# A change to a kernel

A Trainium2 kernel in Tile for eight cores. Each change is traced through the code before it is run; then its result is given, and at the end why.

## The inputs

From the reference program:

~~~python
kernel_name = 'mk_adaln_d2_jaxref_r8_f9ac0c'
~~~

The reference program's inputs, by name, type and shape, before any split over the cores:

~~~text
L0_attn_J: bfloat16 [4, 1024, 128]
L0_attn_W_Q: bfloat16 [128, 128]
L0_attn_W_K: bfloat16 [128, 128]
L0_attn_gamma: bfloat16 [128]
L0_attn_beta: bfloat16 [128]
L0_ffn_gate_w: bfloat16 [8, 128]
L0_ffn_gate_b: bfloat16 [8]
L0_ffn_w1: bfloat16 [8, 128, 512]
L0_ffn_b1: bfloat16 [8, 512]
L0_ffn_w2: bfloat16 [8, 512, 128]
L0_ffn_b2: bfloat16 [8, 128]
L0_c: bfloat16 [4, 128]
L0_wmod: bfloat16 [128, 768]
L1_attn_W_emb: bfloat16 [2048, 128]
L1_attn_W_anchor: bfloat16 [64, 64]
L1_attn_W_out: bfloat16 [128, 1024]
L1_attn_b_out: bfloat16 [128]
L1_ffn_w1_w: bfloat16 [512, 128]
L1_ffn_w1_s: bfloat16 [512]
L1_ffn_w2_w: bfloat16 [512, 128]
L1_ffn_w2_s: bfloat16 [512]
L1_ffn_h1_w: bfloat16 [512, 512]
L1_ffn_h1_s: bfloat16 [512]
L1_ffn_h2_w: bfloat16 [512, 512]
L1_ffn_h2_s: bfloat16 [512]
L1_ffn_w3_w: bfloat16 [128, 512]
L1_ffn_w3_s: bfloat16 [128]
L1_c: bfloat16 [4, 128]
L1_wmod: bfloat16 [128, 768]
~~~

## The kernel

This version passes the check below.

~~~python
import math
from contextlib import ExitStack
import concourse.bass as bass
import concourse.tile as tile
from concourse import mybir
from concourse.libnrt import PhysicalAddress, get_dma_mask_from_physical, logical_to_physical_core_id
from concourse.masks import make_identity
F32 = mybir.dt.float32
BF16 = mybir.dt.bfloat16
ALU = mybir.AluOpType
ACTF = mybir.ActivationFunctionType
AX = mybir.AxisListType
EPS = 1e-5
GROUP = [list(range(8))]
DEL = 0.125
CST = 1.0 / (128.0 * DEL)
def input_shard_spec():
    ab = ("core_a", "core_b")
    return {
        "L0_attn_J": (ab, "hbm", None),
        "L0_c": (ab, None),
        "L1_c": (ab, None),
    }
def kernel(tc: tile.TileContext, ins: dict, outs: list) -> None:
    nc = tc.nc
    with ExitStack() as es:
        es.enter_context(nc.allow_low_precision("bf16 activations"))
        es.enter_context(nc.allow_non_contiguous_dma("small loads"))
        cp = es.enter_context(tc.tile_pool(name="const", bufs=1))
        wp = es.enter_context(tc.tile_pool(name="work", bufs=1))
        sp = es.enter_context(tc.tile_pool(name="small", bufs=2))
        rp = es.enter_context(tc.tile_pool(name="rot", bufs=3))
        ps = es.enter_context(tc.tile_pool(name="psum", bufs=1, space=bass.MemoryType.PSUM))
        V, A, G, P = nc.vector, nc.scalar, nc.gpsimd, nc.tensor
        def py():
            return ps.tile([128, 512], F32, name="py", bufs=8)
        def pyb():
            return ps.tile([128, 1024], BF16, name="py", bufs=8)
        def sc_(a, b):
            return slice(a * b, a * b + b)
        J = ins["L0_attn_J"]
        crow = cp.tile([1, 2, 128], BF16, name="crow")
        wmod = [cp.tile([128, 768], BF16, name=f"wmod{l}") for l in range(2)]
        A.dma_start(out=crow[:, 0, :], in_=ins["L0_c"][:, :])
        A.dma_start(out=wmod[0][:], in_=ins["L0_wmod"][:, :])
        S_ = nc.sync
        x0 = wp.tile([128, 4, 128], BF16, name="x0")
        S_.dma_start(out=x0[:], in_=J[0, :, :].rearrange("(p t) d -> p t d", t=4))
        wq = cp.tile([128, 128], BF16, name="wq")
        wk = cp.tile([128, 128], BF16, name="wk")
        S_.dma_start(out=wq[:], in_=ins["L0_attn_W_Q"][:, :])
        S_.dma_start(out=wk[:], in_=ins["L0_attn_W_K"][:, :])
        stageA = cp.tile([42, 128], BF16, name="stageA")
        stageB = cp.tile([18, 128], BF16, name="stageB")
        row = lambda k: ins[k][:].rearrange("(c p) -> c p", p=128)
        S_.dma_start(out=stageA[0:1, :], in_=row("L0_attn_gamma"))
        S_.dma_start(out=stageA[1:2, :], in_=row("L0_attn_beta"))
        S_.dma_start(out=crow[:, 1, :], in_=ins["L1_c"][:, :])
        S_.dma_start(out=stageA[2:10, :], in_=ins["L0_ffn_gate_w"][:, :])
        S_.dma_start(out=stageA[10:42, :], in_=ins["L0_ffn_b1"][:, :].rearrange("e (c p) -> (e c) p", p=128))
        S_.dma_start(out=wmod[1][:], in_=ins["L1_wmod"][:, :])
        wanc = cp.tile([64, 64], BF16, name="wanc")
        S_.dma_start(out=wanc[:], in_=ins["L1_attn_W_anchor"][:, :])
        gbr = cp.tile([1, 8], BF16, name="gbr")
        S_.dma_start(out=gbr[:], in_=ins["L0_ffn_gate_b"][:].rearrange("(o d) -> o d", o=1))
        wemb = cp.tile([128, 16, 128], BF16, name="wemb")
        wembr = ins["L1_attn_W_emb"][:, :].rearrange("(k p) c -> p k c", p=128)
        wout = cp.tile([128, 1024], BF16, name="wout")
        W1 = cp.tile([128, 8, 512], BF16, name="W1")
        W2 = cp.tile([128, 8, 4, 128], BF16, name="W2")
        fw = cp.tile([128, 2, 4, 128], BF16, name="fw")
        fh = cp.tile([128, 2, 4, 512], BF16, name="fh")
        fw3 = cp.tile([128, 512], BF16, name="fw3")
        b2 = cp.tile([8, 128], BF16, name="b2")
        S_.dma_start(out=b2[:], in_=ins["L0_ffn_b2"][:, :])
        def load_bulk():
            G.memset(wemb[0:1, 0, 0:2], 0.0)
            S_.dma_start(out=wemb[:, 0:8, :], in_=wembr[:, 0:8, :])
            S_.dma_start(out=wout[:], in_=ins["L1_attn_W_out"][:, :])
            S_.dma_start(out=wemb[:, 8:16, :], in_=wembr[:, 8:16, :])
            for e in range(0, 8, 4):
                S_.dma_start(out=W1[:, e : e + 4, :], in_=ins["L0_ffn_w1"][e : e + 4, :, :].rearrange("e d h -> d e h"))
            S_.dma_start(out=stageB[0:1, :], in_=row("L1_attn_b_out"))
            S_.dma_start(out=stageB[1:2, :], in_=row("L1_ffn_w3_s"))
            for i, k in enumerate(["w1_s", "w2_s", "h1_s", "h2_s"]):
                S_.dma_start(out=stageB[2 + 4 * i : 6 + 4 * i, :], in_=row("L1_ffn_" + k))
            for e in range(0, 8, 4):
                S_.dma_start(out=W2[:, e : e + 4, :, :].rearrange("p e c d -> p (e c) d"),
                             in_=ins["L0_ffn_w2"][e : e + 4, :, :].rearrange("e (c p) d -> p (e c) d", p=128))
            for i, k in enumerate(["w1_w", "w2_w"]):
                S_.dma_start(out=fw[:, i, :, :], in_=ins["L1_ffn_" + k][:, :].rearrange("(c p) i -> p c i", p=128))
            for i, k in enumerate(["h1_w", "h2_w"]):
                S_.dma_start(out=fh[:, i, :, :], in_=ins["L1_ffn_" + k][:, :].rearrange("(c p) i -> p c i", p=128))
            S_.dma_start(out=fw3[:], in_=ins["L1_ffn_w3_w"][:, :])
        ones = cp.tile([128, 512], BF16, name="ones")
        V.memset(ones[:], 1.0)
        one11 = cp.tile([1, 1], BF16, name="one11")
        V.memset(one11[:], 1.0)
        warm = cp.tile([1, 1], F32, name="warm")
        A.activation(warm[:], one11[:], ACTF.Gelu)
        ident = cp.tile([128, 128], BF16, name="ident")
        make_identity(nc, ident[:])
        mhalf = cp.tile([128, 8], F32, name="mhalf")
        G.memset(mhalf[:], -0.5)
        ebase = cp.tile([128, 4], F32, name="ebase")
        G.memset(ebase[:], math.e)
        cst_c = cp.tile([128, 1], BF16, name="cst_c")
        V.memset(cst_c[:], CST)
        wab = cp.tile([128, 128], BF16, name="wab")
        G.memset(wab[:], 0.0)
        nms = [cp.tile([128, 128], BF16, name=f"nm{t}") for t in range(4)]
        for t in range(4):
            G.memset(nms[t][:], 0.0)
        iota8 = cp.tile([128, 8], F32, name="iota8")
        G.iota(iota8[:], pattern=[[1, 8]], base=0, channel_multiplier=0, allow_small_or_imprecise_dtypes=True)
        sel = cp.tile([128, 16, 64], BF16, name="sel")
        Cm = cp.tile([128, 128], BF16, name="Cm")
        V.tensor_scalar(Cm[:], ident[:], 1.0, -1.0 / 128.0, ALU.mult, ALU.add)
        def heat(ap, n):
            for _ in range(n):
                P.matmul(ap, lhsT=ones[:, 0:128], rhs=ones[:], start=True, stop=True)
        def bt(ap, n):
            return ap.unsqueeze(1).to_broadcast([128, n, 128])
        def run(*lists):
            lists = [list(l) for l in lists]
            while any(lists):
                for l in lists:
                    if l:
                        l.pop(0)()
        def mods_pe(l):
            cl = py()
            P.matmul(cl[:, 6:7], lhsT=crow[:, l, :], rhs=one11[:], start=True, stop=True)
            th = sp.tile([128, 1], F32, name="th")
            A.activation(th[:], cl[:, 6:7], ACTF.Tanh, scale=0.5)
            scf = sp.tile([128, 1], F32, name="scf")
            sc = sp.tile([128, 2], BF16, name="sc")
            ops = [lambda: V.scalar_tensor_tensor(scf[:], in0=th[:], scalar=1.0, in1=cl[:, 6:7], op0=ALU.add, op1=ALU.mult),
                   lambda: V.tensor_copy(sc[:, 0:1], scf[:]),
                   lambda: V.tensor_tensor(sc[:, 1:2], scf[:], sc[:, 0:1], ALU.subtract)]
            return cl, sc, ops
        def mods_mm(l, cl, sc):
            for j in range(6):
                for s_ in range(2):
                    P.matmul(cl[:, j : j + 1], lhsT=wmod[l][:, sc_(j, 128)], rhs=sc[:, s_ : s_ + 1],
                             start=(s_ == 0), stop=(s_ == 1))
        def mods_cols(l, cl):
            mc = cp.tile([128, 6], F32, name=f"mc{l}")
            D = cp.tile([128, 2], F32, name=f"D{l}")
            o = cp.tile([128, 1], F32, name=f"o{l}")
            m = cp.tile([128, 128], BF16, name=f"MTa{l}")
            ops = [lambda: V.tensor_scalar(mc[:], cl[:, 0:6], 0.5, None, ALU.mult),
                   lambda: V.tensor_scalar(D[:], mc[:, 1::3], 1.0, None, ALU.add),
                   lambda: V.scalar_tensor_tensor(o[:], in0=D[:, 0:1], scalar=-DEL, in1=mc[:, 0:1], op0=ALU.mult,
                                                  op1=ALU.add),
                   lambda: V.tensor_scalar(o[:], o[:], CST, None, ALU.mult),
                   lambda: V.tensor_scalar(m[:], ident[:], D[:, 0:1], o[:], ALU.mult, ALU.add)]
            return mc, D, m, ops
        def clampg(mc, l):
            src = mc[:, 2::3]
            sg = sp.tile([128, 2], F32, name="sg")
            g = cp.tile([128, 2], F32, name=f"g{l}")
            ops = [lambda: V.tensor_scalar(sg[:], src, 0.0, 2.0, ALU.is_ge, ALU.mult),
                   lambda: V.tensor_scalar(sg[:], sg[:], -1.0, None, ALU.add),
                   lambda: V.tensor_tensor(g[:], src, sg[:], ALU.mult),
                   lambda: V.scalar_tensor_tensor(g[:], in0=g[:], scalar=0.25, in1=sg[:], op0=ALU.max, op1=ALU.mult)]
            return g, ops
        class LN:
            def __init__(self, T, name, src):
                t_ = lambda n, w: sp.tile([128] + w, F32, name=n + name, bufs=1)
                self.st, self.mv, self.ve, self.rs, self.nb = (t_("st_", [T, 6]), t_("mv_", [T, 2]), t_("ve_", [T]),
                                                               t_("rs_", [T]), t_("nb_", [T]))
                self.src = src
            def stats(self, a, b):
                bn = lambda t: lambda: V.bn_stats(self.st[:, t, :], self.src(t))
                ag = lambda t: lambda: V.bn_aggr(self.mv[:, t, :], self.st[:, t, :])
                def fin():
                    V.tensor_scalar(self.ve[:, a:b], self.mv[:, a:b, 1], EPS, None, ALU.add)
                    G.tensor_tensor(self.rs[:, a:b], self.ve[:, a:b], mhalf[:, 0 : b - a], ALU.pow)
                return [bn(t) for t in range(a, b)] + [ag(t) for t in range(a, b)] + [fin]
            def centre(self, out, t):
                V.tensor_scalar(out, self.src(t), self.mv[:, t, 0:1], None, ALU.subtract)
            def shifted(self, out, t):
                V.tensor_scalar(out, out, self.rs[:, t : t + 1], DEL, ALU.mult, ALU.add)
            def plain(self, out, t):
                V.tensor_scalar(out, self.src(t), self.mv[:, t, 0:1], self.rs[:, t : t + 1], ALU.subtract, ALU.mult)
        ET = mybir.EngineType
        order = ExitStack()
        order.enter_context(tc.manual_schedule(engines={ET.PE, ET.Activation, ET.DVE, ET.Pool, ET.SP}))
        cl0, sc0, ops = mods_pe(0)
        L0 = LN(4, "a", lambda t: x0[:, t, :])
        h0 = wp.tile([128, 4, 128], BF16, name="h0")
        hT_p, G_p = pyb(), py()
        hs = lambda f: [lambda t=t: f(h0[:, t, :], t) for t in range(4)]
        run(L0.stats(0, 4))
        run(ops, hs(L0.centre))
        mods_mm(0, cl0, sc0)
        BT_p = py()
        P.matmul(BT_p[:, 0:128], lhsT=wk[:], rhs=wq[:], start=True, stop=True)
        BT = wp.tile([128, 128], BF16, name="BT")
        A.copy(BT[:], BT_p[:, 0:128])
        mc0, D0, MTa0, ops = mods_cols(0, cl0)
        g0, ops2 = clampg(mc0, 0)
        run(ops, hs(L0.shifted))
        for t in range(4):
            P.matmul(G_p[:, 0:128], lhsT=h0[:, t, :], rhs=h0[:, t, :], start=(t == 0), stop=(t == 3))
        Gs = [wp.tile([128, 128], BF16, name=f"Gs{i}") for i in range(2)]
        V.tensor_copy(Gs[0][:], G_p[:, 0:128])
        def pair_swap(dsts, srcs):
            with tc.collective(replica_groups=GROUP, alternate_barrier_sems=True, shared_outs=[d[:] for d in dsts],
                               sems=len(dsts)) as cc:
                for arm in tc.SwitchCoreId([ET.Pool], n=128):
                    peer = PhysicalAddress.from_phys(logical_to_physical_core_id(arm.logical ^ 1, arm.node_id_4),
                                                     node_id=arm.node_id_4)
                    for q, (d, s_) in enumerate(zip(dsts, srcs)):
                        cc.remote_dma(d[:], s_[:], remote_sem=cc.sems[q], pid=peer.pnc, routing_id=peer.rid,
                                      dma_engine_mask=0xFFFF)
                for q, d in enumerate(dsts):
                    cc.wait_inc(cc.sems[q], 16, acquire=[d[:]])
        pair_swap(Gs[1:], Gs[:1])
        load_bulk()
        G.memset(sel[:], 1.0)
        G.affine_select(out=sel[:], in_=sel[:], pattern=[[1, 16], [0, 64]], compare_op=ALU.is_equal, fill=0.0,
                        base=0, channel_multiplier=-1)
        run(ops2)
        MmB = wp.tile([128, 256], BF16, name="MmB")
        Mm = MmB[:, 0:128]
        Z_p, Mm_p, CM_p, X_p, stT_p = py(), pyb(), py(), py(), pyb()
        P.matmul(Z_p[:, 0:128], lhsT=BT[:], rhs=MTa0[:], start=True, stop=True)
        Z2 = wp.tile([128, 128], BF16, name="Z2")
        A.copy(Z2[:], Z_p[:, 0:128])
        P.transpose(Mm_p[:, 0:128], MTa0[:], ident[:])
        A.copy(Mm, Mm_p[:, 0:128])
        P.transpose(stT_p[:, 0:42], stageA[:], ident[0:42, 0:42])
        for t in range(4):
            P.transpose(hT_p[:, sc_(t, 128)], h0[:, t, :], ident[:])
        P.matmul(X_p[:, 0:128], lhsT=MTa0[:], rhs=Z2[:], start=True, stop=True)
        X = wp.tile([128, 128], BF16, name="X")
        A.mul(X[:], X_p[:, 0:128], 1.0 / math.sqrt(128.0))
        h0T = wp.tile([128, 512], BF16, name="h0T")
        A.copy(h0T[:], hT_p[:, 0:512])
        P.matmul(CM_p[:, 0:128], lhsT=Cm[:], rhs=MTa0[:], start=True, stop=True)
        cols = cp.tile([128, 42], F32, name="cols")
        A.copy(cols[:], stT_p[:, 0:42])
        HX_p = py()
        P.matmul(HX_p[:], lhsT=X[:], rhs=h0T[:], start=True, stop=True)
        HXT = wp.tile([128, 512], BF16, name="HXT")
        A.copy(HXT[:], HX_p[:])
        CMT = wp.tile([128, 128], BF16, name="CMT")
        A.copy(CMT[:], CM_p[:, 0:128])
        gwT = cp.tile([128, 8], BF16, name="gwT")
        A.copy(gwT[:], stT_p[:, 2:10])
        gc = sp.tile([128, 2], F32, name="gc")
        dg0 = cp.tile([128, 3, 128], BF16, name="dg0")
        V.tensor_scalar(gc[:], cols[:, 0:2], g0[:, 0:1], None, ALU.mult)
        for i, s_ in enumerate((gc[:, 0:1], gc[:, 1:2], g0[:, 1:2])):
            V.tensor_scalar(dg0[:, i, :], ident[:], s_, None, ALU.mult)
        Jn, Jc = py(), py()
        def jpart(dst, lhs, rhs, first):
            for t in range(4):
                P.matmul(dst[:, sc_(t, 128)], lhsT=lhs[:, sc_(t, 128)], rhs=rhs, start=(first and t == 0),
                         stop=(not first and t == 3), skip_group_check=True)
        def gm(part):
            p = py()
            for q in range(2):
                P.matmul(p[:, 0:128], lhsT=Gs[q][:], rhs=MmB[:, part * 128 : part * 128 + 128], start=(q == 0), stop=(q == 1))
            return p
        jpart(Jn, h0T, Mm, True)
        cl1, sc1, ops = mods_pe(1)
        M2_p = py()
        P.matmul(M2_p[:, 0:128], lhsT=CMT[:], rhs=dg0[:, 0, :], start=True, stop=True)
        A.copy(MmB[:, 128:256], M2_p[:, 0:128])
        run(ops)
        GM_p = gm(0)
        GM = wp.tile([128, 128], BF16, name="GM")
        V.tensor_copy(GM[:], GM_p[:, 0:128])
        jpart(Jc, h0T, MmB[:, 128:256], True)
        jpart(Jn, HXT, GM[:], False)
        GMc_p = gm(1)
        GMc = wp.tile([128, 128], BF16, name="GMc")
        A.copy(GMc[:], GMc_p[:, 0:128])
        mods_mm(1, cl1, sc1)
        jpart(Jc, HXT, GMc[:], False)
        mc1, D1, MTa1, ops = mods_cols(1, cl1)
        g1, ops2 = clampg(mc1, 1)
        xf_p = py()
        P.matmul(xf_p[:], lhsT=ident[:], rhs=x0[:].rearrange("p t d -> p (t d)"), start=True, stop=False)
        P.matmul(xf_p[:], lhsT=ones[:, 0:128], rhs=bt(dg0[:, 1, :], 4), start=False, stop=True)
        xf = wp.tile([128, 512], F32, name="xf")
        A.copy(xf[:], xf_p[:])
        rw_p = py()
        P.matmul(rw_p[:, 0:128], lhsT=ones[:, 0:128], rhs=dg0[:, 2, :], start=True, stop=True)
        gb0h = cp.tile([128, 128], BF16, name="gb0h")
        A.copy(gb0h[:], rw_p[:, 0:128])
        dga1 = cp.tile([128, 128], BF16, name="dga1")
        Wc0 = cp.tile([128, 1024], BF16, name="Wc0")
        Wc = cp.tile([128, 1024], BF16, name="Wc")
        woT = cp.tile([128, 8, 128], BF16, name="woT")
        U0 = cp.tile([128, 16, 128], BF16, name="U0")
        U = cp.tile([128, 16, 128], BF16, name="U")
        def prep_wab():
            wa_p = pyb()
            P.transpose(wa_p[0:64, 0:64], wanc[:], ident[0:64, 0:64])
            P.transpose(wa_p[64:128, 64:128], wanc[:], ident[0:64, 0:64])
            A.mul(wab[0:64, 0:64], wa_p[0:64, 0:64], 0.125)
            A.mul(wab[64:128, 64:128], wa_p[64:128, 64:128], 0.125)
        def prep_wc0(i):
            u = py()
            for k in range(4):
                P.matmul(u[:, sc_(k, 128)], lhsT=wemb[:, i * 4 + k, :], rhs=wab[:], start=True, stop=True)
            A.copy(Wc0[:, sc_(i, 512)], u[:])
        def prep_wc(i):
            u = py()
            P.matmul(u[:], lhsT=MTa1[:], rhs=Wc0[:, sc_(i, 512)], start=True, stop=True)
            A.copy(Wc[:, sc_(i, 512)], u[:])
        def prep_wo(i):
            u = py()
            for k in range(4):
                P.matmul(u[:, sc_(k, 128)], lhsT=wout[:, sc_(i * 4 + k, 128)], rhs=dga1[:], start=True, stop=True)
            A.copy(woT[:, sc_(i, 4), :].rearrange("p k o -> p (k o)"), u[:])
        def prep_u0(i, q):
            u = py()
            for k in range(4):
                h = i * 8 + k * 2 + q
                r = sc_(q, 64)
                P.matmul(u[:, sc_(k, 128)], lhsT=wemb[r, 8 + h // 2, :], rhs=woT[r, h // 2, :], start=True, stop=True)
            A.copy(U0[:, i * 8 + q : i * 8 + q + 7 : 2, :], u[:].rearrange("p (k o) -> p k o", k=4))
        def prep_u(i):
            u = py()
            P.matmul(u[:], lhsT=MTa1[:], rhs=U0[:, sc_(i, 4), :].rearrange("p k o -> p (k o)"), start=True, stop=True)
            V.tensor_copy(U[:, sc_(i, 4), :].rearrange("p k o -> p (k o)"), u[:])
        Lb = LN(4, "b", lambda t: Jn[:, sc_(t, 128)])
        x1 = wp.tile([128, 4, 128], F32, name="x1")
        Lc = LN(4, "c", lambda t: x1[:, t, :])
        xn1 = wp.tile([128, 4, 128], BF16, name="xn1")
        h1T = wp.tile([128, 512], BF16, name="h1T")
        def resid(t):
            V.scalar_tensor_tensor(x1[:, t, :], in0=Jc[:, sc_(t, 128)], scalar=Lb.rs[:, t : t + 1], in1=xf[:, sc_(t, 128)],
                                   op0=ALU.mult, op1=ALU.add)
        dgs = cp.tile([128, 17, 128], BF16, name="dgs")
        bob = cp.tile([128, 128], BF16, name="bob")
        dg = lambda a, b: [lambda i=i: V.tensor_scalar(dgs[:, i, :], ident[:], colB[:, 2 + i : 3 + i], None, ALU.mult)
                           for i in range(a, b)]
        rs_ = lambda a, b: [lambda t=t: resid(t) for t in range(a, b)]
        prep_wab()
        stB_p = pyb()
        P.transpose(stB_p[:, 0:18], stageB[:], ident[0:18, 0:18])
        colB = cp.tile([128, 19], F32, name="colB")
        A.copy(colB[:, 0:18], stB_p[:, 0:18])
        dga = lambda: V.tensor_scalar(dga1[:], ident[:], g1[:, 0:1], None, ALU.mult)
        run(Lb.stats(0, 2))
        prep_wc0(0)
        prep_wc0(1)
        run(Lb.stats(2, 4), ops, ops2)
        dga()
        prep_wo(0)
        prep_wo(1)
        run([lambda: V.tensor_tensor(colB[:, 18:19], colB[:, 1:2], g1[:, 1:2], ALU.mult)])
        run(rs_(0, 2))
        run(Lc.stats(0, 2))
        prep_u0(0, 0)
        prep_u0(0, 1)
        run(rs_(2, 4))
        run(Lc.stats(2, 4))
        prep_u0(1, 0)
        prep_u0(1, 1)
        prep_wc(0)
        prep_wc(1)
        heat(py()[:], 6)
        run(dg(0, 2))
        tp = [pyb(), pyb()]
        for i in range(2):
            for t in (2 * i, 2 * i + 1):
                Lc.plain(xn1[:, t, :], t)
                P.transpose(tp[i][:, sc_(t % 2, 128)], xn1[:, t, :], ident[:])
            if i == 0:
                run(dg(2, 4))
        for i in range(2):
            V.tensor_scalar(h1T[:, sc_(i, 256)], tp[i][:, 0:256], D0[:, 1:2], mc0[:, 3:4], ALU.mult, ALU.add)
        W2s = cp.tile([128, 32, 128], BF16, name="W2s")
        def scale_w2(e):
            G.tensor_tensor(W2s[:, sc_(e, 4), :], W2[:, e, :, :], bt(gb0h[:], 4), ALU.mult)
        gss = [None] * 8
        def up(e, c):
            if c == 0:
                gss[e] = rp.tile([128, 4, 512], BF16, name="gs", bufs=4)
            u = py()
            P.matmul(u[:], lhsT=W1[:, e, sc_(c, 128)], rhs=h1T[:], start=True, stop=True)
            A.activation(gss[e][:, c, :], u[:], ACTF.Gelu, bias=cols[:, 10 + e * 4 + c : 11 + e * 4 + c])
        for c in range(4):
            up(0, c)
        scale_w2(0)
        scale_w2(1)
        g_p = py()
        for t in range(4):
            P.matmul(g_p[:, sc_(t, 8)], lhsT=h1T[:, sc_(t, 128)], rhs=gwT[:], start=True, stop=False)
            P.matmul(g_p[:, sc_(t, 8)], lhsT=ones[0:1, 0:128], rhs=gbr[:], start=False, stop=True)
        up(1, 0)
        g = sp.tile([128, 4, 8], F32, name="g")
        V.tensor_copy(g[:], g_p[:, 0:32].rearrange("p (t e) -> p t e", t=4))
        top = sp.tile([128, 4, 8], F32, name="top")
        idx = sp.tile([128, 4, 8], mybir.dt.uint32, name="idx")
        for t in range(4):
            V.max(top[:, t, :], g[:, t, :])
        dd = sp.tile([128, 4], F32, name="dd")
        V.tensor_tensor(dd[:], top[:, :, 1], top[:, :, 0], ALU.subtract)
        ex = sp.tile([128, 4], F32, name="ex")
        G.tensor_tensor(ex[:], ebase[:], dd[:], ALU.pow)
        for e in range(2, 8):
            scale_w2(e)
        G.tensor_copy(bob[:], colB[:, 0:1].to_broadcast([128, 128]))
        b2s = cp.tile([8, 128], BF16, name="b2s")
        V.tensor_tensor(b2s[:], b2[:], gb0h[0:8, :], ALU.mult)
        for t in range(4):
            V.max_index(idx[:, t, :], top[:, t, :], g[:, t, :])
        idf = sp.tile([128, 4, 8], F32, name="idf")
        V.tensor_copy(idf[:], idx[:])
        w01 = sp.tile([128, 4, 2], F32, name="w01")
        V.tensor_scalar(w01[:, :, 0], ex[:], 1.0, None, ALU.add)
        V.reciprocal(w01[:, :, 0], w01[:, :, 0])
        V.tensor_tensor(w01[:, :, 1], ex[:], w01[:, :, 0], ALU.mult)
        wt = wp.tile([128, 4, 8], F32, name="wt")
        wt2 = wp.tile([128, 4, 8], F32, name="wt2")
        for w_, j in ((wt, 0), (wt2, 1)):
            V.tensor_tensor(w_[:], iota8[:].unsqueeze(1).to_broadcast([128, 4, 8]),
                            idf[:, :, j : j + 1].to_broadcast([128, 4, 8]), ALU.is_equal)
            V.tensor_tensor(w_[:], w_[:], w01[:, :, j : j + 1].to_broadcast([128, 4, 8]), ALU.mult)
        V.tensor_tensor(wt[:], wt[:], wt2[:], ALU.add)
        wtb = wp.tile([128, 4, 8], BF16, name="wtb")
        V.tensor_copy(wtb[:], wt[:])
        x2 = wp.tile([128, 4, 128], F32, name="x2")
        Ld = LN(4, "d", lambda t: x2[:, t, :])
        def down_mm(e, y, ts):
            for t in ts:
                for c in range(4):
                    P.matmul(y[:, sc_(t, 128)], lhsT=gss[e][:, c, sc_(t, 128)], rhs=W2s[:, e * 4 + c, :],
                             start=(c == 0), stop=(c == 3))
        def down_acc(e, y, ts):
            for t in ts:
                V.scalar_tensor_tensor(x2[:, t, :], in0=y[:, sc_(t, 128)], scalar=wt[:, t, e : e + 1],
                                       in1=(x1 if e == 0 else x2)[:, t, :], op0=ALU.mult, op1=ALU.add)
        fwT = cp.tile([128, 2, 512], BF16, name="fwT")
        fhT = cp.tile([128, 2, 4, 512], BF16, name="fhT")
        fw3T = cp.tile([128, 4, 128], BF16, name="fw3T")
        def prep_fw(i):
            u = py()
            for c in range(4):
                P.matmul(u[:, sc_(c, 128)], lhsT=fw[:, i, c, :], rhs=dgs[:, i * 4 + c, :], start=True, stop=True)
            A.copy(fwT[:, i, :], u[:])
        def prep_fh(l, i):
            u = py()
            for c in range(4):
                P.matmul(u[:, sc_(c, 128)], lhsT=fh[:, l, c, sc_(i, 128)], rhs=dgs[:, 8 + l * 4 + c, :], start=True,
                         stop=True)
            A.copy(fhT[:, l, i, :], u[:])
        def prep_fw3():
            u = py()
            for i in range(4):
                P.matmul(u[:, sc_(i, 128)], lhsT=fw3[:, sc_(i, 128)], rhs=dgs[:, 16, :], start=True, stop=True)
            A.copy(fw3T[:].rearrange("p a b -> p (a b)"), u[:])
        def extras(e):
            if e == 1:
                wT_p = pyb()
                for t in range(4):
                    P.transpose(wT_p[0:8, sc_(t, 128)], wtb[:, t, :], ident[:])
                V.tensor_copy(wT[:], wT_p[0:8, 0:512])
            if e == 2:
                bp = py()
                for t in range(4):
                    P.matmul(bp[:, sc_(t, 128)], lhsT=wT[:, sc_(t, 128)], rhs=b2s[:], start=True, stop=True)
                V.tensor_tensor(x2[:], x2[:], bp[:].rearrange("p (t d) -> p t d", t=4), ALU.add)
            if 2 <= e < 6:
                prep_u(e - 2)
            if e < 5:
                run(dg(4 + 3 * e, min(7 + 3 * e, 17)))
        wT = wp.tile([8, 512], BF16, name="wT")
        LAG = 5
        for i in range(5, 28 + LAG):
            if i < 32:
                up(i // 4, i % 4)
            if i >= LAG:
                e, t = (i - LAG) // 4, (i - LAG) % 4
                if t == 0:
                    y = py()
                down_mm(e, y, (t,))
                if t == 3:
                    down_acc(e, y, range(4))
                    extras(e)
        A.activation(warm[:], one11[:], ACTF.Exp)
        ys = [py(), py()]
        for c in range(4):
            for t in range(4):
                P.matmul(ys[t // 2][:, sc_(t, 128)], lhsT=gss[7][:, c, sc_(t, 128)], rhs=W2s[:, 28 + c, :],
                         start=(c == 0 and t % 2 == 0), stop=(c == 3 and t % 2 == 1), skip_group_check=True)
        down_acc(7, ys[0], (0, 1))
        run(Ld.stats(0, 2))
        h2 = wp.tile([128, 4, 128], BF16, name="h2")
        for t in range(2):
            Ld.centre(h2[:, t, :], t)
        down_acc(7, ys[1], (2, 3))
        for t in range(2):
            Ld.shifted(h2[:, t, :], t)
        run(Ld.stats(2, 4))
        G.tensor_tensor(Ld.nb[:, 2:4], Ld.mv[:, 2:4, 0], Ld.rs[:, 2:4], ALU.mult)
        G.tensor_scalar(Ld.nb[:, 2:4], Ld.nb[:, 2:4], -1.0, DEL, ALU.mult, ALU.add)
        x2b = wp.tile([128, 4, 128], BF16, name="x2b")
        for t in range(4):
            G.tensor_copy(x2b[:, t, :], x2[:, t, :])
        prep_fw(0)
        prep_fw(1)
        prep_fh(0, 0)
        prep_fh(0, 1)
        prep_fh(0, 2)
        heat(py()[:], 5)
        h2T = wp.tile([128, 4, 128], BF16, name="h2T")
        attn = wp.tile([128, 4, 1024], BF16, name="attn")
        aT = wp.tile([128, 4, 8, 128], BF16, name="aT")
        def shape_h2(i):
            p = pyb()
            for t in (2 * i, 2 * i + 1):
                if i:
                    A.activation(h2[:, t, :], x2[:, t, :], ACTF.Identity, scale=Ld.rs[:, t : t + 1],
                                 bias=Ld.nb[:, t : t + 1])
                P.transpose(p[:, sc_(t % 2, 128)], h2[:, t, :], ident[:])
            A.copy(h2T[:, 2 * i : 2 * i + 2, :].rearrange("p a b -> p (a b)"), p[:, 0:256])
        Ls, Es, nmTs = [None] * 4, [None] * 4, [None] * 4
        def lg_mm(t, q):
            if not q:
                Ls[t] = [None, None]
            Ls[t][q] = py()
            P.matmul(Ls[t][q][:], lhsT=h2T[:, t, :], rhs=Wc[:, sc_(q, 512)], start=True, stop=True)
        def lg_max(t, q):
            V.tensor_reduce(nms[t][:, sc_(q, 8)], Ls[t][q][:].rearrange("p (h a) -> p h a", a=64), AX.X, ALU.max,
                            negate=True)
        nm_p = pyb()
        def lg_tr(t):
            P.transpose(nm_p[:, sc_(t, 128)], nms[t][:], ident[:])
            nmTs[t] = sp.tile([128, 128], BF16, name="nmT", bufs=4)
            A.copy(nmTs[t][:], nm_p[:, sc_(t, 128)])
        def lg_exp(t):
            Es[t] = sp.tile([128, 16, 64], BF16, name="E", bufs=4)
            for q in range(2):
                P.matmul(Ls[t][q][:], lhsT=nmTs[t][:], rhs=sel[:, sc_(q, 8), :].rearrange("p h a -> p (h a)"),
                         start=False, stop=True, skip_group_check=True)
                A.activation(Es[t][:, sc_(q, 8), :].rearrange("p h a -> p (h a)"), Ls[t][q][:], ACTF.Exp)
        z1s, Zs, Rs = [None] * 4, [None] * 4, [None] * 4
        def z1(t):
            z1s[t] = sp.tile([128, 16, 32], BF16, name="z1", bufs=4)
            V.tensor_tensor(z1s[t][:], Es[t][:, :, 0:32], Es[t][:, :, 32:64], ALU.add)
        def Zr(t):
            Zs[t] = sp.tile([128, 16], F32, name="Z", bufs=4)
            V.tensor_reduce(Zs[t][:], z1s[t][:], AX.X, ALU.add)
        def Rc(t):
            Rs[t] = sp.tile([128, 16], F32, name="R", bufs=4)
            V.reciprocal(Rs[t][:], Zs[t][:])
        def scale(E_, t, a, b):
            E_.tensor_tensor(attn[:, t, a * 64 : b * 64].rearrange("p (h a) -> p h a", a=64), Es[t][:, a:b, :],
                             Rs[t][:, a:b].unsqueeze(2).to_broadcast([128, b - a, 64]), ALU.mult)
        def accum(t):
            for q in range(2):
                P.matmul(TT[q][:], lhsT=h2[:, t, :], rhs=attn[:, t, sc_(q, 512)], start=(t == 0), stop=(t == 3))
        def atrans(t):
            p = pyb()
            for k in range(8):
                P.transpose(p[:, sc_(k, 128)], attn[:, t, sc_(k, 128)], ident[:])
            A.copy(aT[:, t, :, :].rearrange("p k n -> p (k n)"), p[:])
        shape_h2(0)
        for t in range(2):
            lg_mm(t, 0)
            lg_mm(t, 1)
        lg_max(0, 0)
        lg_max(0, 1)
        shape_h2(1)
        lg_mm(2, 0)
        lg_tr(0)
        lg_max(1, 0)
        lg_max(1, 1)
        lg_exp(0)
        lg_mm(2, 1)
        lg_tr(1)
        lg_max(2, 0)
        lg_max(2, 1)
        lg_exp(1)
        lg_mm(3, 0)
        lg_mm(3, 1)
        z1(0)
        lg_max(3, 0)
        lg_tr(2)
        lg_exp(2)
        Zr(0)
        lg_max(3, 1)
        Rc(0)
        scale(G, 0, 0, 16)
        prep_fh(0, 3)
        prep_fw3()
        lg_tr(3)
        lg_exp(3)
        z1(1)
        Zr(1)
        z1(2)
        Rc(1)
        scale(G, 1, 0, 16)
        Zr(2)
        z1(3)
        Rc(2)
        scale(V, 2, 0, 8)
        Zr(3)
        scale(V, 2, 8, 16)
        Rc(3)
        scale(V, 3, 0, 8)
        scale(G, 3, 8, 16)
        prep_fh(1, 0)
        TT = [py(), py()]
        accum(0)
        atrans(0)
        prep_fh(1, 1)
        accum(1)
        atrans(1)
        accum(2)
        accum(3)
        mine = [wp.tile([128, 512], BF16, name=f"mine{q}") for q in range(2)]
        theirs = [wp.tile([128, 512], BF16, name=f"theirs{q}") for q in range(2)]
        A.copy(mine[0][:], TT[0][:])
        V.tensor_copy(mine[1][:], TT[1][:])
        pair_swap(theirs, mine)
        P_p = [py(), py()]
        S_p = [py(), py()]
        def anchors(s_, q, src):
            for k in range(4 * q, 4 * q + 4):
                P.matmul(S_p[q][:, k % 4 : k % 4 + 1], lhsT=src[:, sc_(k % 4, 128)], rhs=cst_c[:], start=(s_ == 0 and k % 4 == 0),
                         stop=(s_ == 1 and k % 4 == 3), skip_group_check=True)
            for k in range(4 * q, 4 * q + 4):
                for j in range(2):
                    P.matmul(P_p[q][64 * j : 64 * j + 64, sc_(k % 4, 128)], lhsT=src[:, sc_(2 * (k % 4) + j, 64)],
                             rhs=U[:, 2 * k + j, :], start=(s_ == 0 and k % 4 == 0), stop=(s_ == 1 and k % 4 == 3),
                             skip_group_check=True)
        anchors(0, 0, mine[0])
        anchors(0, 1, mine[1])
        atrans(2)
        atrans(3)
        anchors(1, 0, theirs[0])
        anchors(1, 1, theirs[1])
        Pm = [wp.tile([128, 4, 128], BF16, name=f"Pm{q}") for q in range(2)]
        Ri = []
        for q in range(2):
            S = wp.tile([128, 4], F32, name=f"S{q}")
            V.tensor_scalar(S[:], S_p[q][:, 0:4], 1e-30, None, ALU.max)
            Ri.append(wp.tile([128, 4], F32, name=f"Ri{q}"))
            V.reciprocal(Ri[q][:], S[:])
        for k in range(4):
            A.mul(Pm[0][:, k, :], P_p[0][:, sc_(k, 128)], Ri[0][:, k : k + 1])
        V.tensor_tensor(Pm[1][:], P_p[1][:].rearrange("p (k o) -> p k o", k=4),
                        Ri[1][:].unsqueeze(2).to_broadcast([128, 4, 128]), ALU.mult)
        x3 = wp.tile([128, 4, 128], F32, name="x3")
        xn3 = wp.tile([128, 4, 128], BF16, name="xn3")
        h3T = wp.tile([128, 512], BF16, name="h3T")
        Le = LN(4, "e", lambda t: yps[t // 2][:, sc_(t % 2, 128)])
        yps = [py(), py()]
        for i in range(2):
            for j in range(2):
                P.matmul(yps[i][:, sc_(j, 128)], lhsT=bob[:], rhs=dga1[:], start=(j == 0), stop=False, skip_group_check=True)
                P.matmul(yps[i][:, sc_(j, 128)], lhsT=ident[:], rhs=x2b[:, 2 * i + j, :], start=False, stop=False,
                         skip_group_check=True)
            for q in range(2):
                for j in range(2):
                    for k in range(4 * q, 4 * q + 4):
                        P.matmul(yps[i][:, sc_(j, 128)], lhsT=aT[:, 2 * i + j, k, :], rhs=Pm[q][:, k % 4, :], start=False,
                                 stop=(q == 1 and j == 1 and k == 7), skip_group_check=True)
        sa, sb = Le.stats(0, 2), Le.stats(2, 4)
        run(sa)
        run(sb[:2])
        for t in range(2):
            Le.plain(xn3[:, t, :], t)
        run(sb[2:])
        A.activation(warm[:], one11[:], ACTF.Silu)
        prep_fh(1, 2)
        prep_fh(1, 3)
        for i in range(2):
            A.copy(x3[:, 2 * i : 2 * i + 2, :].rearrange("p t d -> p (t d)"), yps[i][:, 0:256])
        heat(py()[:], 4)
        f1 = wp.tile([128, 2, 4, 256], BF16, name="f1")
        f2 = wp.tile([128, 2, 4, 256], BF16, name="f2")
        f3 = wp.tile([128, 2, 4, 256], BF16, name="f3")
        fl = lambda ap: ap.rearrange("p c n -> p (c n)")
        sgs = [None, None]
        tps = [None, None]
        def ffn_norm(i):
            for t in (2 * i, 2 * i + 1):
                Le.plain(xn3[:, t, :], t)
        def ffn_tr(i):
            p = pyb()
            for t in (2 * i, 2 * i + 1):
                P.transpose(p[:, sc_(t, 128)], xn3[:, t, :], ident[:])
            V.tensor_scalar(h3T[:, sc_(i, 256)], p[:, sc_(i, 256)], D1[:, 1:2], mc1[:, 3:4], ALU.mult, ALU.add)
        def ffn_a(i):
            s_ = sp.tile([128, 1024], BF16, name="s_")
            for q in range(2):
                a_p = py()
                for c in range(2):
                    P.matmul(a_p[:, sc_(c, 256)], lhsT=fwT[:, 0, sc_(2 * q + c, 128)], rhs=h3T[:, sc_(i, 256)], start=True,
                             stop=True)
                A.activation(s_[:, sc_(q, 512)], a_p[:], ACTF.Silu)
            sgs[i] = s_
        def ffn_b(i):
            b_p = [py(), py()]
            for c in range(4):
                P.matmul(b_p[c // 2][:, sc_(c % 2, 256)], lhsT=fwT[:, 1, sc_(c, 128)], rhs=h3T[:, sc_(i, 256)], start=True,
                         stop=True)
            sgs[i] = (b_p, sgs[i])
        def ffn_gate(i):
            b_p, s_ = sgs[i]
            for q in range(2):
                V.tensor_tensor(fl(f1[:, i, 2 * q : 2 * q + 2, :]), b_p[q][:], s_[:, sc_(q, 512)], ALU.mult)
        def ffn_h(i, l, src, dst, split=False, mid=None, last=False):
            us = [py(), py(), py()] if last else [py(), py()]
            reg = lambda c: us[c - 1][:, 0:256] if last and c >= 2 else us[c // 2][:, sc_(c % 2, 256)]
            opens = lambda c: c % 2 == 0 or (last and c == 3)
            shuts = lambda c: c % 2 == 1 or (last and c == 2)
            if split:
                seq = [(c, k) for kk in range(2) for c in range(4) for k in (2 * kk, 2 * kk + 1)]
            else:
                seq = [(c, k) for c in range(4) for k in range(4)]
            for n, (c, k) in enumerate(seq):
                if n == 12 and mid:
                    mid()
                P.matmul(reg(c), lhsT=fhT[:, l, k, sc_(c, 128)], rhs=src[:, i, k, :],
                         start=(k == 0 and opens(c)), stop=(k == 3 and shuts(c)), skip_group_check=True)
                if last and k == 3 and c >= 2:
                    A.activation(dst[:, i, c, :], us[c - 1][:, 0:256], ACTF.Gelu)
                elif c % 2 == 1 and k == 3:
                    A.activation(fl(dst[:, i, c - 1 : c + 1, :]), us[c // 2][:], ACTF.Gelu)
        x4 = wp.tile([128, 2, 256], BF16, name="x4")
        every = W1
        outv = outs[0].rearrange("b n d -> (b n d)").rearrange("(r p f) -> p r f", r=8, p=128)
        def ffn_out(i):
            o_p = py()
            for c in range(4):
                for t in range(2):
                    P.matmul(o_p[:, sc_(t, 128)], lhsT=f3[:, i, c, sc_(t, 128)], rhs=fw3T[:, c, :],
                             start=(c == 0 and t == 0), stop=(c == 3 and t == 1), skip_group_check=True)
            V.tensor_tensor(x4[:, i, :], x3[:, 2 * i : 2 * i + 2, :].rearrange("p t d -> p (t d)"), o_p[:, 0:256], ALU.add)
        ffn_tr(0)
        ffn_norm(1)
        ffn_a(0)
        ffn_tr(1)
        ffn_b(0)
        ffn_gate(0)
        ffn_a(1)
        ffn_b(1)
        ffn_h(0, 0, f1, f2, split=True)
        ffn_gate(1)
        ffn_h(1, 0, f1, f2)
        ffn_h(0, 1, f2, f3)
        ffn_h(1, 1, f2, f3, mid=lambda: ffn_out(0), last=True)
        ffn_out(1)
        with tc.collective(replica_groups=GROUP, alternate_barrier_sems=True, shared_outs=[every[:]], sems=2) as cc:
            for arm in tc.SwitchCoreId([ET.Pool, ET.SP], n=128):
                rank = arm.logical % 8
                root = arm.logical - rank
                phys = [logical_to_physical_core_id(root + r, arm.node_id_4) for r in range(8)]
                masks = [get_dma_mask_from_physical(phys[r], phys[0]) for r in range(8)]
                if rank == 0:
                    cc.wait_entry_barrier(synchronizes=[])
                for i in range(2):
                    if rank:
                        dst = PhysicalAddress.from_phys(phys[0], node_id=arm.node_id_4)
                        cc.remote_dma(every[:, rank, sc_(i, 256)], x4[:, i, :], remote_sem=cc.sems[i], pid=dst.pnc,
                                      routing_id=dst.rid, dma_engine_mask=masks[rank])
                    else:
                        nc.sync.dma_start(out=outv[:, 0, sc_(i, 256)], in_=x4[:, i, :])
                        cc.wait_inc(cc.sems[i], sum(bin(m).count("1") for m in masks[1:]),
                                    acquire=[every[:, :, sc_(i, 256)]])
                        nc.sync.dma_start(out=outv[:, 1:8, sc_(i, 256)], in_=every[:, 1:8, sc_(i, 256)])
        order.close()
~~~

## The check

Each version is built for the chip and then run in the instruction-level simulator with its race detector on. The run must end, and the outputs must be finite and agree with the reference within bounds. A version can fail by a data race, a semaphore race, a deadlock, NaN or inf, wrong values, a read of memory that it has not written, or a refusal by the build. The simulator fills memory that was never written with NaN and refuses most reads of bytes that still belong to an earlier tile. Tile gives a tile its slot at its first write; tiles of one tag take their slots in the order in which the code first writes them, while other ready work may be reordered; a deadlock over slots is found when the kernel is built.

## Change 1, to the kernel above

~~~diff
--- before.py
+++ after.py
@@ -265,16 +265,16 @@
                 P.matmul(p[:, 0:128], lhsT=Gs[q][:], rhs=MmB[:, part * 128 : part * 128 + 128], start=(q == 0), stop=(q == 1))
             return p
         jpart(Jn, h0T, Mm, True)
+        GM_p = gm(0)
+        GM = wp.tile([128, 128], BF16, name="GM")
+        V.tensor_copy(GM[:], GM_p[:, 0:128])
         cl1, sc1, ops = mods_pe(1)
         M2_p = py()
         P.matmul(M2_p[:, 0:128], lhsT=CMT[:], rhs=dg0[:, 0, :], start=True, stop=True)
+        jpart(Jn, HXT, GM[:], False)
         A.copy(MmB[:, 128:256], M2_p[:, 0:128])
         run(ops)
-        GM_p = gm(0)
-        GM = wp.tile([128, 128], BF16, name="GM")
-        V.tensor_copy(GM[:], GM_p[:, 0:128])
         jpart(Jc, h0T, MmB[:, 128:256], True)
-        jpart(Jn, HXT, GM[:], False)
         GMc_p = gm(1)
         GMc = wp.tile([128, 128], BF16, name="GMc")
         A.copy(GMc[:], GMc_p[:, 0:128])
@@ -342,10 +342,6 @@
                            for i in range(a, b)]
         rs_ = lambda a, b: [lambda t=t: resid(t) for t in range(a, b)]
         prep_wab()
-        stB_p = pyb()
-        P.transpose(stB_p[:, 0:18], stageB[:], ident[0:18, 0:18])
-        colB = cp.tile([128, 19], F32, name="colB")
-        A.copy(colB[:, 0:18], stB_p[:, 0:18])
         dga = lambda: V.tensor_scalar(dga1[:], ident[:], g1[:, 0:1], None, ALU.mult)
         run(Lb.stats(0, 2))
         prep_wc0(0)
@@ -354,7 +350,6 @@
         dga()
         prep_wo(0)
         prep_wo(1)
-        run([lambda: V.tensor_tensor(colB[:, 18:19], colB[:, 1:2], g1[:, 1:2], ALU.mult)])
         run(rs_(0, 2))
         run(Lc.stats(0, 2))
         prep_u0(0, 0)
@@ -365,8 +360,12 @@
         prep_u0(1, 1)
         prep_wc(0)
         prep_wc(1)
+        stB_p = pyb()
+        P.transpose(stB_p[:, 0:18], stageB[:], ident[0:18, 0:18])
+        colB = cp.tile([128, 19], F32, name="colB")
+        A.copy(colB[:, 0:18], stB_p[:, 0:18])
+        V.tensor_tensor(colB[:, 18:19], colB[:, 1:2], g1[:, 1:2], ALU.mult)
         heat(py()[:], 6)
-        run(dg(0, 2))
         tp = [pyb(), pyb()]
         for i in range(2):
             for t in (2 * i, 2 * i + 1):
~~~

### Trace

1. The hunks in order.
 - Hunk 1 moves `GM_p = gm(0)`, the `GM` tile and its `V.tensor_copy` above `mods_pe(1)`. It also moves `jpart(Jn, HXT, GM[:], False)` above `A.copy(MmB[:, 128:256], ...)`. Tag "py" (8 banks) sees GM_p before cl1 and M2_p.
 - Hunk 2 removes `stB_p`, its transpose, `colB` and the copy into `colB[:, 0:18]`.
 - Hunk 3 removes the write of `colB[:, 18:19]`.
 - Hunk 4 adds the stB_p, colB and column 18 lines after `prep_wc(1)`, column 18 now as a plain call, and deletes `run(dg(0, 2))` after `heat`.

2. Hunk 1, operands. `gm(0)` reads `Gs[0]`, `Gs[1]` and `MmB[:, 0:128]`. `Gs[0]` comes from `V.tensor_copy(Gs[0][:], G_p...)`. `Gs[1]` comes from the pair_swap, whose `cc.wait_inc(cc.sems[q], 16, acquire=[d[:]])` precedes. `Mm` comes from `A.copy(Mm, Mm_p...)`. `HXT` and `h0T` are copied on A before. GM is written before the moved `jpart` reads it. All sources precede their readers.

3. Can the new order on PE, V and A form a cycle? PE runs Jn's opening, gm(0), cl1's matmul, M2, then Jn's closing, which waits for V's GM copy. That copy waits only for gm(0). A's Tanh waits for cl1's matmul, which does not need GM. V's `run(ops)` follows the GM copy and needs Tanh. The peer's send of `Gs[0]` lies before all of this on each core. No edge points backwards.

4. Slots of "py". First writes run cl0, BT_p, G_p, Z_p, Mm_p, stT_p, hT_p, X_p; these are eight. CM_p then needs a release: cl0's last reader is in `mods_cols(0, cl0)`, already run. HX_p, Jn, GM_p, cl1, M2_p, Jc and GMc_p follow. BT_p, G_p, Z_p, Mm_p, hT_p and X_p have readers issued earlier, and stT_p is last read by the `gwT` copy before Jn. Held for long are only Jn, Jc and cl1, so five banks keep turning. No slot cycle is seen.

5. Does the early closing of Jn disturb accumulation? `start=(first and t == 0)` clears Jn's bank once; the remaining three column blocks overwrite on clear bits, and the second call adds. The Trainium skill's PSUM page states that first_mm clears the bits of its own 2 KiB bank on the written quadrants; no other tile shares Jn's bank while it lives. Jc's opening, moved after Jn's closing, is in another bank. This closes.

6. Hunks 2 to 4, colB. Who reads it between the old place and the new? `dg` names colB in a lambda body, evaluated when called; the first remaining call is `run(dg(2, 4))`, after the new definition. `bob` reads `colB[:, 0:1]` later still. Column 18 reads `g1`, written by ops2 in `run(Lb.stats(2, 4), ops, ops2)`, earlier. stageB's rows are loaded in `load_bulk`. The bank for stB_p is available: Jn, Jc and cl1 have had their last readers issued. This closes.

7. Hunk 4, the deleted `run(dg(0, 2))`. Does another call write `dgs[:, 0, :]` and `dgs[:, 1, :]`? The remaining calls are `run(dg(2, 4))`, writing 2 and 3, and in extras `run(dg(4 + 3 * e, min(7 + 3 * e, 17)))`:
 - e=0: 4, 5, 6
 - e=1: 7, 8, 9
 - e=2: 10, 11, 12
 - e=3: 13, 14, 15
 - e=4: 16
 Indices 0 and 1 have no writer. No memset covers `dgs`.

8. Are those two blocks read? `prep_fw(0)` runs `P.matmul(u[:, sc_(c, 128)], lhsT=fw[:, i, c, :], rhs=dgs[:, i * 4 + c, :], ...)`. With i=0 and c=0 the rhs is `dgs[:, 0, :]`; c=1 reads `dgs[:, 1, :]`; c=2 and 3 read written blocks. `prep_fw(0)` is called unconditionally after expert 7. The first matmul there reads 128 x 128 bf16 that nothing wrote. The const pool has bufs=1 and a distinct name, so no earlier tile of that tag left data there either. The poison would then pass through `fwT[:, 0, :]` into `ffn_a`.

9. The remaining places hold: operands are legal, and no new tile size is added. The fault is one and certain on every schedule: `prep_fw(0)` reads `dgs[:, 0:2, :]`, whose only writer was deleted. The NaN in the output would be its consequence, met later. The forecast is a failure by a read of unwritten memory at that matmul.

Verdict before the run: it reads memory that it has not written, or goes out of bounds (chance of passing: 3 in 100).

### Result

The version read memory that it had not written, or went out of bounds.

~~~text
concourse.bass_interp.WorkerFailure: Worker process crashed during simulation: 1 (exit code 1), 2 (exit code 1), 3 (exit code 1), 4 (exit code 1), 5 (exit code 1), 6 (exit code 1), 7 (exit code 1), 8 (exit code 1)
Worker 1 raised RuntimeError: Attempt to read data for sbuf tensor dgs_527 (id: 96) accessed memory that's uninitialized
(The other workers' errors are in this exception's `raised`, and on stderr.)
~~~

## Trying a fix

Steps 7 and 8 found this fault: the message's `dgs_527` is the tile `dgs`, whose blocks 0 and 1 lost their writer `run(dg(0, 2))` and are read by `prep_fw(0)`. A repair has to write both blocks after `colB` is filled; the deleted line's old place, after `heat`, does so.

~~~diff
--- before.py
+++ after.py
@@ -367,4 +367,5 @@
         V.tensor_tensor(colB[:, 18:19], colB[:, 1:2], g1[:, 1:2], ALU.mult)
         heat(py()[:], 6)
+        run(dg(0, 2))
         tp = [pyb(), pyb()]
         for i in range(2):
~~~

The restored call writes `dgs[:, 0, :]` and `dgs[:, 1, :]` from `ident` and columns 2 and 3 of `colB`, both copied a few lines earlier, so all 17 blocks have a writer before `prep_fw(0)`. No tile or byte is added. The moves of Jn's closing and of `colB` stay; the first failure could have hidden an ordering fault in them, but the trace's steps 3 to 6 find none, so the remaining risk is small. Chance of passing: 93 in 100.

The patched version passed the check.

The run confirms that the missing writer was the only fault the check found: the moves of Jn's closing and of `colB` passed with it, though neither was tested alone, and the patched version was not run on a chip. The patch cures the fault. It gives up only the deletion of `run(dg(0, 2))`. Widening `run(dg(2, 4))` to `run(dg(0, 4))` is another place to mend.

## Why change 1 failed

The deciding rule, no read of unwritten memory, comes from the check. Before the change, `run(dg(0, 2))` ahead of `prep_fw(0)` protected these blocks. The message prints no instruction, but `prep_fw(0)` is their only reader, so it is very likely the one. A chip would be harmed too: by the code, `fwT[:, 0, 0:256]` would be formed from whatever bytes lay in SBUF and feed `ffn_a` (not run).

The trace in hindsight. The forecast was right and for the real cause. Step 7 decided it by listing every `dg` range, and step 8 found the reader.

The failing run did not settle the values that steps 3 to 5 lead to. The patched version keeps those moves and passed, which agrees with their reasoning on order, slots and accumulation.

To carry over. When a change deletes one of several calls that fill a buffer by index ranges, list the ranges of the calls that remain and compare their union with every index that later code reads.
